# A change to a kernel

A Trainium2 kernel in raw Bass. Each change is traced through the code before it is run; then its result is given, and at the end why.

## The inputs

From the reference program:

~~~python
kernel_name = 'mk_seq_postln_d1_jaxref_r8_4b2c8f'
~~~

The reference program's inputs, by name, type and shape:

~~~text
L0_attn_hidden: float32 [4, 1024, 128]
L0_attn_norm1_w: float32 [128]
L0_attn_norm2_w: float32 [128]
L0_attn_g_wq: float32 [128, 128]
L0_attn_g_kv_down: float32 [128, 32]
L0_attn_g_k_up: float32 [32, 32]
L0_attn_g_v_up: float32 [32, 32]
L0_attn_g_wo: float32 [128, 128]
L0_attn_l_wq: float32 [128, 128]
L0_attn_l_wk: float32 [128, 32]
L0_attn_l_wv: float32 [128, 32]
L0_attn_l_wo: float32 [128, 128]
L0_ffn_sg_w: float32 [256, 128]
L0_ffn_su_w: float32 [256, 128]
L0_ffn_sd_w: float32 [128, 256]
L0_ffn_router_w: float32 [8, 128]
L0_ffn_routing_bias: float32 [8]
L0_ffn_wg: float32 [8, 256, 128]
L0_ffn_wu: float32 [8, 256, 128]
L0_ffn_wd: float32 [8, 128, 256]
~~~

## The kernel

This version passes the check below. Parts that the changes do not touch are left out, as marked.

~~~python
from contextlib import ExitStack
import concourse.bass as bass
from concourse import mybir
F32 = mybir.dt.float32
U32 = mybir.dt.uint32
F16 = mybir.dt.float16
ALU = mybir.AluOpType
ACT = mybir.ActivationFunctionType
AX = mybir.AxisListType
P = 128
D = 128
HEADS, GROUPS, HD = 16, 4, 8
REP = HEADS // GROUPS
B, S = 4, 1024
TPB = S // P
TILES = B * TPB
WINDOW = 32
CT = 4
# ... lines 19 to 23 left out
VW = 32
EXPERTS, FF = 8, 256
UNITS = (1 + EXPERTS) * FF // P
WEIGHTS = 2 * FF + FF // P * D
EXPERT_LOADS, GLOBAL_LOADS, LOCAL_LOADS = 5, 5, 5
RMS_EPS, LN_EPS = 1e-6, 1e-5
BANK = 512
def nth(steps, name):
    return steps.index(name) + 1
LAYERS = 2
SLOT_COLS = 2 * BANK
RING_SLOTS, PROB_SLOTS = 2, 6
SIDES = 2
LAG, SHUT_LAG, BAND_LAG, MASK_AT = 2, 4, 4, 2
KEYS = 32
BLOCKS_OF_KEYS = S // KEYS
GAIN = 2.0 ** 11
PARTS = 2
QUARTERS = PARTS * PARTS
TURNED = REP + 1
TURNS = 3
LOCAL_STEPS = 2
LAST_LOCALS = 4
# ... lines 47 to 53 stand in the diff
SHARE_CHUNKS = (4, 2, 2)
SHARE_TILES = tuple(CT * n for n in SHARE_CHUNKS)
TILES_SO_FAR = tuple(sum(SHARE_TILES[:n + 1]) for n in range(SHARES))
SHARE_FIRST = (0,) + TILES_SO_FAR[:-1]
POSITIONS = 2 * TILES + EXPERTS
SHARE_ENDS = tuple(2 * tiles - EXPERTS for tiles in TILES_SO_FAR[:-1]) + (POSITIONS,)
SHARE_BEGINS = (0,) + SHARE_ENDS[:-1]
SHARE_POSITIONS = tuple(end - begin for begin, end in zip(SHARE_BEGINS, SHARE_ENDS))
READY_POSITIONS = tuple(SHARE_BEGINS[FINAL] + EXPERTS * (part + 1) for part in range(FINAL)) + (POSITIONS,)
CAPACITY = TILES
X_BLOCKS = EXPERTS * CAPACITY + EXPERTS
LISTS = tuple(EXPERTS * (part + 1) for part in range(SHARES))
LATE = CHUNKS - 2
TO_ROW, FIRST_EXPERT, GAIN_AT, WEIGHT = range(D, D + 4)
ROW = D + 4
SCAN, ENDS = 8, 16
SHIFTS = tuple(tuple(2 ** n for n in range(6) if 2 ** n < tiles) for tiles in SHARE_TILES)
END_SHIFTS = tuple(tuple(2 ** n for n in range(6) if 2 ** n < entries) for entries in LISTS)
ROUTE = [(0, "route_add"), (1, "route_stats"), (2, "route_moments"), (4, "route_power"), (8, "route_token"), (10, "route_turn"), (12, "route_move"), (14, "route_logits"), (15, "route_bias")]
CHOOSE = [(17, "choose_exp"), (18, "choose", "prob"), (19, "choose", "first"), (20, "choose", "second"),
          (21, "choose", "third"), (22, "choose", "weights"), (23, "choose_rank"), (24, "choose", "totals"), (25, "choose", "scan"),
          (26, "choose", "slots"), (27, "choose", "slot1"), (28, "choose", "slot2"), (29, "choose", "blocks"),
          (30, "choose", "ends"), (31, "choose", "starts"), (32, "choose", "past"), (33, "choose", "rows"),
# ... lines 77 to 79 left out
INSIDE = [CHOOSE + SEND,
          CHOOSE[:1] + [(17, "choose", "prob"), (17, "choose", "first"), (20, "choose", "second"), (20, "choose", "third"),
                        (26, "choose", "weights"), (28, "choose_rank"), (34, "choose", "totals"), (34, "choose", "scan"),
                        (35, "choose", "slots"), (35, "choose", "slot1"), (36, "choose", "slot2")]
          + [(46 + i, "send", i) for i in range(SENT_INSIDE)]]
ROUTE_AT = {0: 172, 1: 188, 2: 210, 3: 0, 4: 0, 5: 0}
P_DVE = [["one_plus", "prob", "top1", "is1", "place1", "first1", "mark", "pick1", "others",
         "top2", "is2", "place2", "first2", "pick2", "picks", "total", "inverse", "weight2", "gain", "weight1",
         "totals", "earlier", *(f"scan{n}" for n in SHIFTS[part]), "slot", "slot_start", "base", "chosen1", "slot1",
         "chosen2", "slot2", "index1", "index2", "over", *(["avail"] if part else []),
         *(["early_left", "early_more", "early_first", "second_from"] if part else ["fresh"]),
         *(["mid_left", "mid_first", "third_from"] if part == FINAL else []), *(["rest"] if part else []),
         *(["early_over", "early"] if part < FINAL else []),
         *(f"ends{n}" for n in END_SHIFTS[part]), "start", "gap", "jump", "past", "leap", "block", "place", "row",
         "owners", "expert", "weights_at", "table", *(["clipped", "newly"] if part < FINAL else []),
         *(["taken_first", "taken_rest"] if 0 < part < FINAL else [])] for part in range(SHARES)]
LOCAL_OFFSETS = {3: [2], 4: [2], 5: [2, 6], 6: [2, 6], 7: [2, 6]}
LOCAL_INSIDE = {(b, qt): offsets for b in range(1, B) for qt, offsets in LOCAL_OFFSETS.items()} | {(B - 1, TPB - 1): [2, 6, 10, 14]}
PAUSES = {(1, 3, CT): 38}
CHUNK_ORDER = [(0, 0, 0), (0, 0, 1), (0, 1, 0), (0, 1, 1), (1, 0, 0), (0, 2, 0), (1, 0, 1), (0, 2, 1),
               (1, 1, 0), (0, 3, 0), (1, 1, 1), (0, 3, 1), (1, 2, 0), (1, 2, 1), (1, 3, 0), (1, 3, 1)]
PREPARE = [(0, "square"), (2, "sum"), (3, "invert"), (4, "refine"), (5, "scale"), (8, "turn_tokens"),
           (9, "move_tokens"), (11, "project", 0), (12, "rotate", 0), (14, "project", 1), (15, "rotate", 1),
           (16, "add"), (17, "turn_values"), (18, "move_values"), (18, "square_heads"), (20, "sum_heads"),
           (21, "invert_heads"), (22, "normalise"), (23, "split_heads"), (25, "pair_parts"),
           (28, "turn_parts", 2), (29, "move_parts", 2), (31, "turn_parts", 0), (32, "move_parts", 0),
           (32, "spread_keys"), (34, "turn_parts", 1), (35, "move_parts", 1)]
PREPARE_STEPS, PREPARE_VALUES = 36, 18
# ... lines 108 to 113 stand in the diff
BAND_AT, REPEAT_BAND_AT = -36, -31
ROUTE_CONSTANTS_AT, ROUTE_MADE = 20, 11
CONSTANT_NAMES = ("rank", "numbers", "regions", "first_slots", "origins", "origins_twice", "origins_thrice", "multiples")
CONSTANT_SIZES = (EXPERTS, max(SHARE_POSITIONS), EXPERTS, EXPERTS, EXPERTS + 1, 2 * EXPERTS + 1, 3 * EXPERTS + 1, EXPERTS * (CAPACITY + 1))
CONSTANTS = sum(CONSTANT_SIZES)
CLEAR_ROWS_EVERY, ROWS_CLEARED = 8, EXPERTS + 1
BAND_STEPS = 17
FILLED = {0: (1, 0), 1: (1, 1), 3: (2, 0)}
FILL_PAIRS = [c * CT // 2 + pair for c in FILLED for pair in range(CT // 2)]
FILLS = len(FILL_PAIRS)
FILL_BUFFERS = 4
FILL = [(6, "fill_gate", 0), (7, "fill_gated", 0), (12, "fill_hidden", 0), (15, "fill_gate", 1), (16, "fill_gated", 1),
        (18, "fill_gate", 2), (19, "fill_gate", 3), (19, "fill_hidden", 1), (20, "fill_down", 0), (21, "fill_down", 1),
        (22, "fill_gated", 2), (23, "fill_gated", 3), (23, "fill_moved", 0), (23, "fill_moved", 1), (24, "fill_gate", 4),
        (25, "fill_gated", 4), (26, "fill_hidden", 2), (27, "fill_hidden", 3), (32, "fill_gate", 5), (33, "fill_gated", 5),
        (33, "fill_hidden", 4), (34, "fill_hidden", 5), (36, "fill_added", 0), (37, "fill_added", 1)]
FILL_END = [(1, "fill_down", 2), (1, "fill_down", 3), (1, "fill_moved", 2), (1, "fill_moved", 3), (2, "fill_down", 4),
            (2, "fill_down", 5), (2, "fill_moved", 4), (2, "fill_moved", 5), (8, "fill_added", 2), (8, "fill_added", 3),
            (8, "fill_added", 4), (8, "fill_added", 5)]
class Steps:
    def __init__(self, engine, steps, semaphore, value):
        self.engine, self.steps, self.semaphore, self.value = engine, steps, semaphore, value
    def __call__(self, name, instruction, *operands):
        before = self.value(nth(self.steps, name) - 1)
# ... lines 138 to 142 left out
def choice_tiles(sb):
# ... lines 144 to 146 left out
    v["logits"] = [sb(f"route_logits{part}", [P, SHARE_TILES[part], EXPERTS]) for part in range(SHARES)]
# ... lines 148 to 155 left out
def choose(dve, st, v, part, p_dve, ranked, stage):
    step = Steps(dve, P_DVE[part], p_dve, lambda n: n)
    tiles, positions, begin, entries = SHARE_TILES[part], SHARE_POSITIONS[part], SHARE_BEGINS[part], LISTS[part]
# ... lines 159 to 169 left out
    of_stage = slice(begin, begin + positions)
# ... lines 171 to 180 left out
    if stage == "prob":
# ... lines 182 to 184 left out
    if stage == "first":
# ... lines 186 to 191 left out
    if stage == "second":
# ... lines 193 to 196 left out
    if stage == "third":
# ... lines 198 to 200 left out
    if stage == "totals":
        step("totals", dve.tensor_copy, scan[0][:, SCAN:SCAN + tiles, :], ranked[1])
        step("earlier", dve.tensor_copy, slot, ranked[0])
    if stage == "scan":
# ... lines 205 to 207 left out
    if stage == "slots":
# ... lines 209 to 211 left out
    if stage == "slot1":
# ... lines 213 to 216 left out
    if stage == "slot2":
        step("index1", dve.tensor_copy, index[:, of_part, 0], slot1)
        step("index2", dve.tensor_copy, index[:, of_part, 1], slot2)
    if stage == "blocks":
# ... lines 221 to 242 left out
    if stage == "ends":
# ... lines 244 to 246 left out
    if stage == "starts":
# ... lines 248 to 251 left out
    if stage == "past":
# ... lines 253 to 256 left out
    if stage == "rows":
# ... lines 258 to 260 left out
    if stage == "experts":
# ... lines 262 to 269 left out
            if part:
                for n, name in enumerate(("taken_first", "taken_rest")):
                    step(name, dve.tensor_tensor, taken[:, 0:EXPERTS], taken[:, 0:EXPERTS],
                         newly[:, n * EXPERTS:(n + 1) * EXPERTS], ALU.add)
    if stage == "weights":
        step("total", dve.tensor_tensor, total, top1, top2, ALU.add)
        step("inverse", dve.reciprocal, total, total)
        step("weight2", dve.tensor_tensor, marked[:, of_part, WEIGHT], top2, total, ALU.mult)
        step("gain", dve.tensor_tensor, top1, top1, top2, ALU.subtract)
        step("weight1", dve.tensor_tensor, marked[:, of_part, GAIN_AT], top1, total, ALU.mult)
def slot_order():
    order, step, local = [], 0, iter((1, b, qt) for b in range(B) for qt in range(TPB))
    banks, lodging = {}, {}
    def add_local(bank, host=None):
        nonlocal step
        tile = next(local)
        step += PAUSES.get(tile, 0)
        order.append((tile, None, None, step))
        if host is None:
            banks[tile] = bank
        else:
            lodging[tile] = host
    for j, (b, qt) in enumerate((b, qt) for b in range(B) for qt in range(TPB)):
        start, inside = step, list(LOCAL_INSIDE.get((b, qt), []))
# ... lines 294 to 300 stand in the diff
                order.append(((0, b, qt), kt, pair, step))
                step += 1
    left = B * TPB - sum(len(v) for v in LOCAL_INSIDE.values())
    for i in range(left):
        add_local(SIDES + i - (left - SIDES) if i >= left - SIDES else (j + 1 + i) % 2)
        step += 1 if i >= left - LAST_LOCALS else LOCAL_STEPS
    assert next(local, None) is None
    return order, banks, lodging
def attention_layers(nc, st):
    x, ident, ident_half, band, select = (st[k] for k in ("x", "ident", "ident_half", "band", "select"))
    order, banks, lodging = slot_order()
    chunk_number = {chunk: k for k, chunk in enumerate(CHUNK_ORDER)}
    ROUTED = [(2, n * CT // TPB, n % (TPB // CT)) for n in range(LATE)]
    chunk_number.update({chunk: k for k, chunk in enumerate(ROUTED)})
    local_number = {chunk: k for k, chunk in enumerate(c for c in CHUNK_ORDER if c[0] == 1)}
    weighed_in = []
    for n, (tile, kt, pair, step) in enumerate(order):
        if kt is None:
            weighed_in.append((step + BAND_LAG, 0, n, tile, kt))
        elif pair:
            diagonal = kt == tile[2]
            weighed_in.append((step + (SHUT_LAG if diagonal else LAG), diagonal, n - 1, tile, kt))
    weighed_in.sort()
    first_step, last_step, tile_last = {}, {}, {}
    for when, _, _, tile, _ in weighed_in:
        host = lodging.get(tile, tile)
        first_step.setdefault(host, when)
        last_step[host] = tile_last[tile] = when
    hosts = list(last_step)
    hosts.sort(key=last_step.get)
    USES = len(hosts)
    members = [[host] + [tile for tile in lodging if lodging[tile] == host] for host in hosts]
    position = {tile: u for u in range(USES) for tile in members[u]}
    place_of = {tile: k for u in range(USES) for k, tile in enumerate(members[u])}
    members_so_far = [sum(len(members[v]) for v in range(u + 1)) for u in range(USES)]
    adds_so_far = [sum(1 + (len(members[v]) > 1) for v in range(u + 1)) for u in range(USES)]
    bank_of = [banks[host] for host in hosts]
    first_weighed = {u: first_step[host] for u, host in enumerate(hosts)}
    last_weighed = {u: last_step[host] for u, host in enumerate(hosts)}
    slots = [(tile, kt, pair) for tile, kt, pair, _ in order]
    slot_step = [step for _, _, _, step in order]
    weighings = [(tile, kt, n) for _, _, n, tile, kt in weighed_in]
    weigh_at, firsts, lasts, tile_weighed = {}, {}, {}, {}
    for w, (when, _, _, tile, _) in enumerate(weighed_in):
        weigh_at.setdefault(when, []).append(w)
        firsts.setdefault(position[tile], w)
        lasts[position[tile]] = w
        tile_weighed[tile] = w + 1
    for u in range(USES):
        assert weighings[firsts[u]][0] == hosts[u]
    N = len(slots)
    score_at = {s: n for n, s in enumerate(slot_step)}
    shut_at = {s + MASK_AT: n for n, s in enumerate(slot_step) if slots[n][1] == slots[n][0][2]}
    banded_at = {s + MASK_AT: n for n, s in enumerate(slot_step) if slots[n][1] is None}
    shut_number = {n: k for k, n in enumerate(shut_at.values())}
    banded_number = {n: k for k, n in enumerate(banded_at.values())}
    weighing_of = {}
    for w, (tile, kt, n) in enumerate(weighings):
        weighing_of[n] = w
        if kt is not None:
            weighing_of[n + 1] = w
    ot_at, ot_last, ot_free = [], [None] * TURNED_TILES, []
    for u in range(USES):
        at = ot_at[-1] + len(members[u - 1]) if u else 0
        at = at if at + len(members[u]) <= TURNED_TILES else 0
        held = [ot_last[k] for k in range(at, at + len(members[u])) if ot_last[k] is not None]
        ot_at.append(at)
        ot_free.append(max(held) + 1 if held else 0)
# ... lines 369 to 375 stand in the diff
    for u in sorted(range(USES), key=first_weighed.get):
        before[u] = next((v for v in sorted(range(USES), key=first_weighed.get, reverse=True)
                          if bank_of[v] == bank_of[u] and first_weighed[v] < first_weighed[u]), None)
        assert before[u] is None or added_step[before[u]] <= first_weighed[u], (hosts[u], hosts[before[u]])
        assert not ot_free[u] or added_step[ot_free[u] - 1] <= last_weighed[u]
    chosen_after = {sum(SHARE_CHUNKS[:part + 1]) - 1: part for part in range(FINAL)}
    part_of_chunk = [part for part in range(SHARES) for _ in range(SHARE_CHUNKS[part])]
    def stages_beside(starts, route_starts=()):
        beside = {}
        for k, start in enumerate(route_starts):
            for when, *stage in ROUTE + (INSIDE[chosen_after[k]] if k in chosen_after else []):
                beside.setdefault(start + when, []).append((ROUTED[k], *stage))
        for chunk, start in zip(CHUNK_ORDER, starts):
            for when, *stage in PREPARE:
                if stage[0] in ("turn_values", "move_values", "spread_keys") and not chunk[0]:
                    continue
                beside.setdefault(start + when, []).append((chunk, *stage))
        return beside
    def banks_of(starts, route_starts=()):
        bank_for, free_from, beside = {}, [min(starts)] * SIDES, stages_beside(starts, route_starts)
        start_of = dict(zip(CHUNK_ORDER, starts)) | dict(zip(ROUTED, route_starts))
        moved_at = [{tuple(stage): when for when, *stage in PREPARE + ROUTE + (INSIDE[chosen_after[k]] if k in chosen_after else [])}
                    for k in range(LATE)]
        for s in sorted(beside):
            for chunk, *stage in beside[s]:
                if stage[0] not in SIDE_MOVES:
                    continue
                bank = free_from.index(min(free_from))
                if free_from[bank] > s:
                    return None
                k = chunk_number[chunk] if chunk[0] == 2 else 0
                moved = (SIDE_MOVES[stage[0]], *(("totals",) if stage[0] == "choose_rank" else stage[1:]))
                free_from[bank] = start_of[chunk] + moved_at[k][moved] + 1
                bank_for[chunk, *stage] = bank
        return bank_for
    starts = list(FIRST_STARTS)
    for layer, b, c in CHUNK_ORDER[len(starts):]:
        ready = added_step[position[0, b, c * CT + CT - 1]] + 1 if layer else 0
        if layer and b >= 2:
            ready = max(ready, tile_last[1, b - 2, TPB - 1] + 1 - PREPARE_VALUES)
        start = max(starts[-1] + SPACING, ready)
        while banks_of(starts + [start]) is None:
            start += 1
        starts.append(start)
    for chunk, start in zip(CHUNK_ORDER, starts):
        needed = min(slot_step[n] for n, (tile, _, _) in enumerate(slots) if tile[:2] == chunk[:2] and tile[2] // CT == chunk[2])
# ... lines 422 to 428 stand in the diff
    beside, bank_for = stages_beside(starts, route_starts), banks_of(starts, route_starts)
    fills = {}
    for first, entries in ((starts[-1], FILL), (slot_step[N - LAST_LOCALS], FILL_END)):
# ... lines 432 to 437 stand in the diff
    with ExitStack() as ctx:
        def sb(name, shape, dt=F32):
            return ctx.enter_context(nc.sbuf_tensor(name, shape, dt))
        def ps(name, shape, dt=F32):
            return ctx.enter_context(nc.psum_tensor(name, shape, dt))
        def sem(name):
            return ctx.enter_context(nc.semaphore(name))
        def two(name, shape, dt=F32):
            return [sb(f"{name}{p}", shape, dt) for p in range(2)]
        qs, ks, kd, va, vd = (st[k] for k in ("qs", "ks", "kd", "va", "vd"))
        prob = sb("prob", [P, PROB_SLOTS * SLOT_COLS])
        sums = sb("sums", [P, REP, P // VW, VW])
        rden = sb("rden", [P, REP * P // VW, 1 + LODGERS])
        on = sb("on", [P, 1 + LODGERS, P // VW, REP, HD])
        ot = sb("ot", [P, TURNED_TILES, P])
        ps_s = ps("ps_s", [P, RING_SLOTS * SLOT_COLS])
        ps_v = [ps(f"ps_v{p}", [P, REP, P]) for p in range(2)]
        ps_p = [ps(f"ps_p{p}", [P, BANK]) for p in range(SIDES)]
        def sums_bank(u):
            return ps_v[bank_of[u]][:] if bank_of[u] < 2 else ps_p[bank_of[u] - 2][:].rearrange("p (r q) -> p r q", r=REP)
        def values_of(tile, kb):
            _, b, _ = tile
            first = kb * P + LODGE - place_of[tile] * LODGED
            return st["vd_all"][b % 2][:, first:first + P]
        def scores_at(n, at_col, width):
            first = n % RING_SLOTS * SLOT_COLS + at_col
# ... lines 464 to 467 left out
        def key_blocks(qt):
            blocks = [(4 * qt, 0, 2 * KEYS, 4 * KEYS), (4 * qt + 2, 2 * KEYS, 2 * KEYS, BANK + 8 * KEYS),
                      (4 * qt + 1, KEYS, 2 * KEYS, BANK), (4 * qt + 3, 3 * KEYS, KEYS, 12 * KEYS)]
            return blocks + ([(4 * qt - 1, 0, KEYS, 0)] if qt else [])
        def side_tokens(chunk):
            return ps_p[bank_for[chunk, "turn_tokens"]][:]
        def side_projected(chunk, h):
            return ps_p[bank_for[chunk, "project", h]][:].rearrange("p (t d) -> p t d", t=2)
        def side_values(chunk):
            return ps_p[bank_for[chunk, "turn_values"]][:].rearrange("p (b t d) -> p b t d", b=4, t=CT)
        def side_parts(chunk, j):
            return ps_p[bank_for[chunk, "turn_parts", j]][:].bitcast(F16).rearrange("p (r n) -> p r n", n=2 * P)
# ... lines 480 to 496 left out
        scored, exped, shut, banded, weighed = (sem(n) for n in ("scored", "exped", "shut", "banded", "weighed"))
# ... lines 498 to 511 left out
        R_STEPS = (["sum"] + [f"stats{t}" for t in range(CT)] + [f"moments{t}" for t in range(CT)]
# ... lines 513 to 516 left out
        def after(engine, semaphore, value):
            if value > 0:
                engine.wait_ge(semaphore, value)
# ... lines 520 to 527 left out
        def side_route(chunk):
            return ps_p[bank_for[chunk, "route_turn"]][:]
# ... lines 530 to 534 left out
        def fill_scores(n):
            return ps_s[:, n % RING_SLOTS * SLOT_COLS:(n % RING_SLOTS + 1) * SLOT_COLS]
# ... lines 537 to 545 left out
        def side_logits(chunk):
            return ps_p[bank_for[chunk, "route_logits"]][:, 0:CT * EXPERTS].rearrange("p (t e) -> p t e", e=EXPERTS)
        def side_ranks(chunk):
            tiles = SHARE_TILES[part_of_chunk[chunk_number[chunk]]]
            return ps_p[bank_for[chunk, "choose_rank"]][:, 0:2 * tiles * EXPERTS].rearrange(
                "p (k t e) -> p k t e", k=2, e=EXPERTS)
        def batch_weighed(layer, b):
            return max(tile_weighed[layer, b, qt] for qt in range(TPB))
        def batch_scored(b):
            return max(n for n, (tile, _, _) in enumerate(slots) if tile[1] == b) + 1
# ... lines 556 to 560 left out
        def at_every_step(attend, stages):
            for s in STEPS_ALL:
                attend(s)
                for chunk, name, *where in beside.get(s, []):
                    if name in stages:
                        stages[name](chunk, chunk_number[chunk], *where)
                for name, n in fills.get(s, []):
# ... lines 568 to 571 left out
        def _(sp):
# ... lines 573 to 586 left out
            for k, chunk in enumerate(ROUTED):
                after(sp, r_dve, route_value(k - 1, "sum"))
# ... lines 589 to 591 left out
        def _(pool):
            newest, sent = [], [0] * FINAL
            def issued(semaphore, value):
                newest[:] = [(semaphore, value)]
            def square(chunk, k):
                layer, b, c = chunk
                if layer:
                    pool.wait_ge(added, adds_so_far[position[0, b, c * CT + CT - 1]])
# ... lines 600 to 603 left out
                after(pool, xt_turned, k)
# ... lines 605 to 612 left out
            def add(chunk, k):
                pool.wait_ge(rope, rope_value(k, 1, "sine_odd"))
                after(pool, norm, norm_value(k - 1, "normed"))
                pool.tensor_tensor(roped[:], roped[:], tsin[:], ALU.add).then_inc(roped_ready, 1)
                issued(roped_ready, k + 1)
            def square_heads(chunk, k):
                pool.wait_ge(roped_ready, k + 1)
                after(pool, split, SPLITS * k)
# ... lines 621 to 630 left out
            def spread_keys(chunk, k):
# ... lines 632 to 635 left out
                pool.wait_ge(*newest[0])
                for part in range(FINAL):
                    after(pool, st["dispatched"][part], sent[part])
# ... lines 639 to 672 left out
            def set_block_ones(p):
                pool.wait_ge(blocks_zeroed, 3 * (p + 1))
                pool.wait_ge(*newest[0])
# ... lines 676 to 679 left out
            def shut_later(n):
                pool.wait_ge(exped, n + 1)
# ... lines 682 to 716 left out
            def fill_hidden(n):
                pool.wait_ge(fill_silus, n + 1)
                pool.wait_ge(fill_ups, n + 1)
                after(pool, fill_downs, n - FILL_BUFFERS + 1)
# ... lines 721 to 750 left out
        def _(act):
            def invert(chunk, k):
                act.wait_ge(summed, SUM * k + 2)
                after(act, xn_ready, k)
# ... lines 755 to 765 left out
            def attend(s):
# ... lines 767 to 773 left out
                if s not in score_at:
                    return
                n = score_at[s]
# ... lines 777 to 779 left out
                act.activation(probs_at(n, 0, SLOT_COLS), scores_at(n, 0, SLOT_COLS), ACT.Exp,
                               scale=HD ** -0.5 / GAIN ** 2).then_inc(exped, 1)
            def route_move(chunk, k):
# ... lines 783 to 785 left out
                else:
                    after(act, r_logits, k)
# ... lines 788 to 792 left out
            def fill_gated(n):
# ... lines 794 to 796 left out
                after(act, fill_hiddens, n - FILL_BUFFERS + 1)
# ... lines 798 to 800 left out
            def fill_moved(n):
                act.wait_ge(fill_downs, n + 1)
                if not n:
                    act.wait_ge(weighed, weighing_of[N - LAST_LOCALS - 1] + 1)
# ... lines 805 to 809 left out
        def _(dve):
# ... lines 811 to 827 left out
            def move_tokens(chunk, k):
# ... lines 829 to 833 left out
                after(dve, projected, 2 * k)
                dve.tensor_scalar(xt[:], side_tokens(chunk), st["norm_w"][chunk[0]][:], None, ALU.mult
                                  ).then_inc(xt_ready, 1)
            def rotate(chunk, k, h):
# ... lines 838 to 841 left out
                after(dve, norm, norm_value(k - 1, "normed"))
# ... lines 843 to 857 left out
                if layer:
                    after(dve, values_turned, local_number[chunk])
# ... lines 860 to 891 left out
            def split_heads(chunk, k):
                dve.wait_ge(norm, norm_value(k, "normed"))
                after(dve, turned, TURNS * k)
# ... lines 895 to 898 left out
            def move_parts(chunk, k, j):
# ... lines 900 to 903 left out
                if j == TURNS - 1:
                    if layer:
                        after(dve, keys_out, GROUPS * local_number[chunk])
# ... lines 907 to 917 left out
            def heads_of(u):
                count = len(members[u])
# ... lines 920 to 923 left out
                after(dve, heads_turned, u)
# ... lines 925 to 929 left out
                after(dve, y_ready, ot_free[u])
                dve.transpose(ot[:, ot_at[u]:ot_at[u] + count, :].rearrange("p k q -> p (k q)"),
                              on[:, 0:count].rearrange("p k b r d -> p (k b r d)")).then_inc(heads_turned, 1)
            def add_tokens(u):
                dve.wait_ge(y_ready, u + 1)
                count = len(members[u])
                for first, end in [(0, 1), (1, count)][:1 + (count > 1)]:
                    _, b, qt = members[u][first]
                    of = x[:, b * TPB + qt:b * TPB + qt + end - first, :]
                    dve.tensor_tensor(of, of, sums_bank(u)[:, first:end, :], ALU.add).then_inc(added, 1)
            def band_of(n):
                if not banded_number[n]:
                    dve.wait_ge(band_made, BAND_STEPS)
                dve.wait_ge(exped, n + 1)
                dve.tensor_tensor(probs_at(n, 0, SLOT_COLS), probs_at(n, 0, SLOT_COLS), band[:], ALU.mult
                                  ).then_inc(banded, 1)
            sums_at = {last_weighed[u]: u for u in range(USES)}
            assert len(sums_at) == USES
            def attend(s):
                if s in banded_at:
                    band_of(banded_at[s])
                if s in project_at:
                    add_tokens(project_at[s])
# ... lines 953 to 957 left out
            def route_add(chunk, k):
                _, b, c = chunk
                dve.wait_ge(added, adds_so_far[position[1, b, c * CT + CT - 1]])
                dve.wait_ge(r_loaded, 16 * (k + 1))
                of = x[:, tiles_of(chunk), :]
                route_step(k)("sum", dve.tensor_tensor, of, of, r_in[:], ALU.add)
# ... lines 964 to 984 left out
            def choose_stage(chunk, k, stage):
                part = chosen_after[k]
                if stage == "prob":
                    dve.wait_ge(p_exped[part], 1)
                if stage == "totals":
                    dve.wait_ge(p_ranked[part], 1)
                    dve.wait_ge(route_made, ROUTE_MADE)
                ranked = [side_ranks(chunk)[:, n] for n in range(2)] if stage == "totals" else None
                choose(dve, st, choice, part, p_dve[part], ranked, stage)
            at_every_step(attend, {"sum": sum_squares, "refine": refine_tokens, "move_tokens": move_tokens,
# ... lines 995 to 999 left out
        def _(pe):
# ... lines 1001 to 1005 left out
            def turn_tokens(chunk, k):
                pe.wait_ge(xn_ready, k + 1)
                take_side(bank_for[chunk, "turn_tokens"], xt_ready, k + 1)
# ... lines 1009 to 1011 left out
            def project_tokens(chunk, k, h):
# ... lines 1013 to 1017 left out
                take_side(bank_for[chunk, "project", h], rope, rope_value(k, h, "values"))
# ... lines 1019 to 1023 left out
            def turn_values(chunk, k):
# ... lines 1025 to 1027 left out
                take_side(bank_for[chunk, "turn_values"], values_out, GROUPS * (local_number[chunk] + 1))
# ... lines 1029 to 1032 left out
            def turn_parts(chunk, k, j):
                pe.wait_ge(paired, PAIRINGS * (k + 1))
                take_side(bank_for[chunk, "turn_parts", j], parts_out, turn_value(k, j))
# ... lines 1036 to 1041 left out
                        for r in range(REP):
                            last = pe.transpose(side_parts(chunk, j)[:, r, t * P:(t + 1) * P],
                                                pairs[:, 2 * j + t, r].rearrange("p g i d -> p (g i d)"), ident_half[:])
                last.then_inc(turned, 1)
            def route_turn(chunk, k):
                pe.wait_ge(r_dve, route_value(k, TOKEN))
                take_side(bank_for[chunk, "route_turn"], r_moved, k + 1)
                for t in range(CT):
                    last = pe.transpose(side_route(chunk)[:, t * P:(t + 1) * P], x[:, tiles_of(chunk).start + t, :], ident[:])
                last.then_inc(r_turned, 1)
            def route_logits(chunk, k):
                pe.wait_ge(r_moved, k + 1)
                if not k:
                    pe.wait_ge(st["experts_loaded"], 16 * EXPERT_LOADS)
                take_side(bank_for[chunk, "route_logits"], r_dve, route_value(k, "logit"))
                for t in range(CT):
                    last = pe.matmul(side_logits(chunk)[:, t, :], routed_tokens(k)[:, t, :], st["w_router"][:], start=True, stop=True)
                last.then_inc(r_logits, 1)
            def choose_rank(chunk, k):
                pe.wait_ge(route_made, ROUTE_MADE)
                part = chosen_after[k]
                picks = choice["picks"][:, 0:SHARE_TILES[part], :]
                pe.wait_ge(p_dve[part], picked(part, "picks"))
# ... lines 1065 to 1071 stand in the diff
                    chunk = (layer, b, qt // CT)
# ... lines 1073 to 1079 stand in the diff
                    blocks = key_blocks(qt)
                    for m, (kb, at_query, width, at_col) in enumerate(blocks):
                        first = qt * P + at_query
                        last = pe.matmul(scores_at(n, at_col, REP * width).rearrange("p (r q) -> p r q", r=REP),
                                         kd[b % 2][:, kb, :], qs[b % QUERY_BATCHES][:, :, first:first + width], start=True,
                                         stop=True)
                    last.then_inc(scored, 1)
                    return
                for j in range(2):
                    g = 2 * pair + j
                    rows = slice(g * KEYS, (g + 1) * KEYS)
                    last = pe.matmul(scores_at(n, j * BANK, BANK).rearrange("p (r q) -> p r q", r=REP),
                                     ks[b % QUERY_BATCHES][rows, kt * P:(kt + 1) * P], qs[b % QUERY_BATCHES][rows, :, qt * P:(qt + 1) * P],
                                     start=True, stop=True)
                last.then_inc(scored, 1)
            def weigh(w):
                tile, kt, n = weighings[w]
                layer, b, qt = tile
                u = position[tile]
                bank = sums_bank(u)
                if layer:
                    pe.wait_ge(banded, banded_number[n] + 1)
                elif kt == qt:
                    pe.wait_ge(shut, shut_number[n + 1] + 1)
                else:
                    pe.wait_ge(exped, n + 2)
                if qt % CT == 0 and (kt == qt or layer):
                    chunk = (layer, b, qt // CT)
# ... lines 1108 to 1111 left out
                if u == USES - LAST_LOCALS:
# ... lines 1113 to 1115 left out
                elif w == firsts[u] and before[u] is not None:
                    pe.wait_ge(added, adds_so_far[before[u]])
                if layer:
                    blocks = key_blocks(qt)
# ... lines 1120 to 1129 left out
                last.then_inc(weighed, 1)
            def project_heads(u):
                pe.wait_ge(heads_turned, u + 1)
                for k, (layer, _, _) in enumerate(members[u]):
                    last = pe.matmul(sums_bank(u)[:, k, :], ot[:, ot_at[u] + k, :], st["wo"][layer][:], start=True, stop=True)
                last.then_inc(y_ready, 1)
            def fill_gate(n):
                if not n:
                    pe.wait_ge(exped, N - LAST_LOCALS)
                after(pe, fill_ups, n - RING_SLOTS + 1)
                for f in range(2 * FF // P):
                    last = pe.matmul(fill_scores(n)[:, f * 2 * P:(f + 1) * 2 * P], weights[:, f * P:(f + 1) * P], fill_tokens(n),
                                     start=True, stop=True)
                last.then_inc(fill_gates, 1)
            def fill_down(n):
                pe.wait_ge(fill_hiddens, n + 1)
                if not n:
                    pe.wait_ge(added, adds_so_far[USES - LAST_LOCALS - 1])
                after(pe, fill_moves, n - 1)
                hidden = fill_hidden_to[n % FILL_BUFFERS].rearrange("p (f t n) -> p f t n", f=2, t=2)
                for t in range(2):
                    for f in range(2):
                        at_col = 2 * FF + f * D
                        last = pe.matmul(fill_sums(n)[:, t, :], hidden[:, f, t, :], weights[:, at_col:at_col + D], start=f == 0,
# ... lines 1154 to 1161 stand in the diff
                    weigh(w)
            at_every_step(attend, {"turn_tokens": turn_tokens, "project": project_tokens, "turn_values": turn_values,
                                   "turn_parts": turn_parts, "route_turn": route_turn, "route_logits": route_logits,
                                   "choose_rank": choose_rank, "fill_gate": fill_gate, "fill_down": fill_down})
PAIRS = POSITIONS // 2
SHARE_PAIRS = tuple(end // 2 for end in SHARE_ENDS)
READY_PAIRS = tuple(end // 2 for end in READY_POSITIONS)
RING = 8
GROUP = 4
SHARED_FIRST = [8, 9, 10, 11]
SHARED_LAST = [12, 13, 14, 15, 4, 5]
SEQUENCE = ([("shared", j) for j in SHARED_FIRST] + [("routed", m) for m in range(PAIRS)] + [("shared", j) for j in SHARED_LAST])
ROUTED_AT = {m: n for n, (kind, m) in enumerate(SEQUENCE) if kind == "routed"}
SHARED_AT = {j: n for n, (kind, j) in enumerate(SEQUENCE) if kind == "shared"}
MARKED_AT = {ROUTED_AT[m] + 2: m // GROUP for m in range(0, PAIRS, GROUP)}
LATE_BEGIN, LATE_AT = 1, 4
PICK_AT = {1: {"blocks": 4, "ends": 4, "starts": 5, "past": 5, "rows": 6, "experts": 6},
           2: {"prob": 8, "first": 8, "second": 9, "third": 9, "weights": 9, "totals": 11, "scan": 11, "slots": 11, "slot1": 12,
               "slot2": 12, "blocks": 13, "ends": 14, "starts": 15, "past": 16, "rows": 17, "experts": 18}}
TURN_AT = {c: SHARED_AT[c * CT // 2] - 3 if c * CT // 2 in SHARED_LAST else SHARED_FIRST.index(c * CT // 2) // 2 - 1
           for c in range(LATE) if c not in FILLED} | {c: LATE_AT + c - LATE for c in range(LATE, CHUNKS)}
LOGITS_AT = LATE_AT + 2
GATHERED_AT = {0: 34, 1: 36, 3: 38, 4: 40, 2: 41, 5: 42, 6: 46, 7: 47}
LAST = 2
IN_TIME = [f for f, when in GATHERED_AT.items() if f not in FILLED and when <= SHARED_AT[2 * f] + LAST]
END_AT = {f: SHARED_AT[2 * f + 1] + LAST if f in IN_TIME else when + 1 for f, when in GATHERED_AT.items()}
# ... lines 1188 to 1192 left out
def expert_phase(nc, ins, out, st):
# ... lines 1194 to 1200 left out
    LATE_STEPS = (["sum"] + [f"stats{t}" for t in range(LATE_TILES)] + [f"moments{t}" for t in range(LATE_TILES)]
                  + ["var_eps", "shift", "logit"])
    with ExitStack() as ctx:
# ... lines 1204 to 1247 left out
        results = sorted(END_AT, key=END_AT.get)
        powers = results
        def after(engine, semaphore, value):
            if value > 0:
                engine.wait_ge(semaphore, value)
        def part_of(m):
            return sum(m >= end for end in SHARE_PAIRS)
        def group_of(m):
            return sum(m >= end for end in READY_PAIRS)
# ... lines 1257 to 1260 left out
        def routed_before(n):
            return sum(kind == "routed" for kind, _ in SEQUENCE[:max(n, 0)])
# ... lines 1263 to 1266 left out
        def beside(n):
            return n > ROUTED_AT[PAIRS - 1] and n % 2 == 1
        def y_of(n):
            return ps_h[:].rearrange("p f t n -> p (f t n)")[:, 0:2 * D].rearrange("p (t d) -> p t d", d=D) if beside(n) else ps_y[:]
        def y_before(n):
            return max([k for k in range(n) if beside(k) == beside(n)], default=-1)
        def turned_at(step):
            return [c for c, when in TURN_AT.items() if when == step]
        TURNED = sorted(TURN_AT, key=TURN_AT.get)
        block = ctx.enter_context(nc.Block())
        @block.sync
        def _(sp):
# ... lines 1279 to 1287 left out
            for m in range(PAIRS):
                if m % GROUP == 0:
                    after(sp, p_dve[part_of(m)], picked(part_of(m), "row"))
# ... lines 1291 to 1294 left out
                after(sp, rows_turned, m - RING + 1)
                after(sp, marks_read, len(MARKS) * ((m - RING) // GROUP + 1))
# ... lines 1297 to 1343 left out
        def _(act):
            def silu(n):
                act.wait_ge(gates, n + 1)
                after(act, hiddens, n - 1)
                act.activation(gated[n % 2][:], gate(n), ACT.Silu).then_inc(silus, 1)
            def move_rows(m):
                act.wait_ge(rows_turned, m + 1)
                after(act, gates, ROUTED_AT[m] - 1)
# ... lines 1352 to 1355 left out
            def move_hidden(n):
                act.wait_ge(h_turned, SEQUENCE[n][1] + 1)
                after(act, downs, n - 1)
# ... lines 1359 to 1364 left out
            def normed(f):
                place = results.index(f)
                act.wait_ge(f_dve[f], nth(END, "shift"))
                after(act, out_stored[place % RESULTS], 16 * (place // RESULTS))
# ... lines 1369 to 1378 left out
            for step in STEPS:
# ... lines 1380 to 1392 left out
                for f in [f for f, when in END_AT.items() if when + END_STEPS[f] == step]:
# ... lines 1394 to 1396 left out
        def _(dve):
# ... lines 1398 to 1407 left out
            def multiply(n):
                dve.wait_ge(silus, n + 1)
                if routed(n):
                    after(dve, h_turned, routed_before(n - 1))
                    to = hidden[n % 2][:]
                else:
                    after(dve, downs, n - 1)
# ... lines 1415 to 1456 left out
            for n in STEPS:
# ... lines 1458 to 1463 left out
                if n == LATE_BEGIN:
                    dve.wait_ge(x_loaded, 16)
                    late_step()("sum", dve.tensor_tensor, x[:, late, :], x[:, late, :], x_in[:], ALU.add)
# ... lines 1467 to 1479 left out
                for part, stage in [(part, stage) for part, at in PICK_AT.items() for stage, when in at.items() if when == n]:
                    if stage == "prob":
                        dve.wait_ge(p_exped[part], 1)
                    if stage == "totals":
                        dve.wait_ge(p_ranked[part], 1)
                    choose(dve, st, choice, part, p_dve[part], [ps_r[:, 1 + k] for k in range(2)], stage)
                for f in [f for f, when in GATHERED_AT.items() if when == n]:
                    combine(f, n)
                for f in [f for f, when in END_AT.items() if when == n]:
# ... lines 1489 to 1492 left out
                for f in [f for f, when in END_AT.items() if when + END_STEPS[f] - 1 == n]:
# ... lines 1494 to 1497 left out
        def _(pe):
# ... lines 1499 to 1510 left out
            def gate_up(n):
# ... lines 1512 to 1516 left out
                after(pe, hiddens, n - 1)
# ... lines 1518 to 1526 left out
            def turn_hidden(n):
                pe.wait_ge(hiddens, n + 1)
                after(pe, h_moved, SEQUENCE[n][1])
# ... lines 1530 to 1540 left out
            def turn_tokens(c):
# ... lines 1542 to 1546 left out
            def down(n):
# ... lines 1548 to 1552 left out
                after(pe, y_out, y_before(n) + 1)
                if beside(n):
# ... lines 1555 to 1563 left out
            for c in turned_at(-1):
                turn_tokens(c)
            for n in STEPS:
# ... lines 1567 to 1574 left out
                for part in [part for part, at in PICK_AT.items() if at.get("weights", -2) + 1 == n]:
# ... lines 1576 to 1585 left out
                for c in turned_at(n):
                    if c >= LATE:
                        pe.wait_ge(l_tokens, CT * (c - LATE + 1))
                    turn_tokens(c)
# ... lines 1590 to 1644 left out
def program(nc, ins, out):
    with ExitStack() as ctx:
# ... lines 1647 to 1676 left out
        for name, size in names.items():
# ... lines 1678 to 1698 left out
def kernel(**inputs):
# ... lines 1700 to 1702 left out
    a = {k.replace("L0_attn_", "").replace("L0_ffn_", ""): np.asarray(v) for k, v in inputs.items()}
# ... lines 1704 to 1729 left out
    arrays = {f"in_{k}": np.ascontiguousarray(v) for k, v in arrays.items()}
    nc = bacc.Bacc("TRN2", target_bir_lowering=False, num_devices=1)
    ins = {k[3:]: nc.dram_tensor(k, v.shape, mybir.dt.from_np(v.dtype), kind="ExternalInput").ap()
           for k, v in arrays.items()}
# ... lines 1734 to 1736 left out
~~~

## The check

Each version is built for the chip and then run in the instruction-level simulator with its race detector on. The run must end, and the outputs must be finite and agree with the reference within bounds. A version can fail by a data race, a semaphore race, a deadlock, NaN or inf, wrong values, a read of memory that it has not written, or a refusal by the build. The simulator fills memory that was never written with NaN and refuses most reads of bytes that still belong to an earlier tile. The race detector takes semaphore waits and drains, with what follows from them, as order. Queue order serves between TensorE's matmuls and transposes, except in the row-tile case below; on another engine it does not order a compute instruction's write after an earlier compute instruction's read, whatever the distance. It also counts as data races, when nothing orders them, two engines on one PSUM bank and 32-partition quadrant, reads included; two matmuls from different row tiles of one tiling mode into one bank and quadrant; and two Pool instructions in which different Q7 cores both read or both write the same 16 partitions, the cores being counted from each operand's start partition. A wait on an engine's compute instruction covers its earlier compute instructions. Most reads of SBUF or PSUM bytes last written under another tensor's name are refused, padding included.

## Change 1, to the kernel above

~~~diff
--- before.py
+++ after.py
@@ -47,7 +47,7 @@
 LODGERS, LODGED = 2, HD + 1
 TURNED_TILES = LODGERS + 2
 LODGE = (LODGERS * LODGED + KEYS - 1) // KEYS * KEYS
-POST, LAST_POST = 3, 2
+POST, LODGERS_POST, LAST_POST = 3, 5, 2
 VALUE_BATCHES, QUERY_BATCHES = 3, 3
 SHARES = 3
 FINAL = SHARES - 1
@@ -108,6 +108,9 @@
 SIDE_MOVES = {"turn_tokens": "move_tokens", "project": "rotate", "turn_values": "move_values", "turn_parts": "move_parts",
               "route_turn": "route_move", "route_logits": "route_bias", "choose_rank": "choose"}
 SPACING = 14
+SIDE_WORK = {"turn_tokens": 0.5, "project": 1, "turn_values": 0.5, "turn_parts": 0.5, "route_turn": 0.5, "route_logits": 0.5,
+             "choose_rank": 0.5}
+TOGETHER_BEHIND = 1
 FIRST_STARTS = (-37, -16)
 CLEAR_VALUES_AT, CLEAR_BLOCKS_AT = {-33: 1, -32: 2}, {-31: 0, -15: 1}
 ONES_AT, BLOCK_ONES_AT = {-20: 1, -18: 2}, {-6: 0, -4: 1}
@@ -294,7 +297,7 @@
         banks[0, b, qt] = j % 2
         for kt in [qt] + list(range(qt)):
             if inside and step - start >= inside[0]:
-                add_local((j + 1) % 2, (0, b, qt) if len(inside) <= LODGERS else None)
+                add_local((j + 1) % 2, (0, b, qt) if len(LOCAL_INSIDE[b, qt]) <= LODGERS else None)
                 inside.pop(0)
                 step += 1
             for pair in range(2):
@@ -369,7 +372,7 @@
         ot_last[at:at + len(members[u])] = [u] * len(members[u])
     project_at, added_step = {}, []
     for u in range(USES):
-        begin = max(last_weighed[u] + (LAST_POST if u >= USES - LAST_LOCALS else POST), added_step[-1] + 1 if u else 0)
+        begin = max(last_weighed[u] + (LAST_POST if u >= USES - LAST_LOCALS else LODGERS_POST if len(members[u]) > 1 else POST), added_step[-1] + 1 if u else 0)
         project_at[begin] = u
         added_step.append(begin)
     before = {}
@@ -422,7 +425,7 @@
         assert start + PREPARE_STEPS <= needed, (chunk, start, needed)
     route_starts = []
     for k, (_, b, c) in enumerate(ROUTED):
-        start = max(ROUTE_AT[k], added_step[position[1, b, c * CT + CT - 1]] + 1)
+        start = max(ROUTE_AT[k], added_step[position[1, b, c * CT + CT - 1]] + 1, route_starts[-1] + ROUTE[-1][0] + 1 if k else 0)
         while banks_of(starts, route_starts + [start]) is None:
             start += 1
         route_starts.append(start)
@@ -432,6 +435,12 @@
         for when, *stage in entries:
             fills.setdefault(first + when, []).append(stage)
     STEPS_ALL = range(min(beside), max(max(beside), max(fills), added_step[-1]) + 1)
+    side_work = {s: sum(SIDE_WORK.get(stage[1], 0) for stage in beside.get(s, [])) + 2 * sum(weighings[w][1] is None for w in weigh_at.get(s, []))
+                 + (len(members[project_at[s]]) / 2 if s in project_at else 0) + (s in banded_at) / 2 for s in STEPS_ALL}
+    scores_in = {}
+    for s, n in score_at.items():
+        together = slots[n][2] == 1 and side_work[s - 2] >= TOGETHER_BEHIND
+        scores_in.setdefault(s - together, []).append(n)
     ROPE = ["cosine", "sine_even", "sine_odd", "values"]
     NORM = ["head_sum", "head_mean", "head_square", "head_product", "head_factor", "head_scale", "normed"]
     SUM, SPLITS, PAIRINGS = 6, PARTS, 3
@@ -1065,7 +1074,7 @@
                 take_side(bank_for[chunk, "choose_rank"], p_dve[part], picked(part, "earlier"))
                 pe.matmul(side_ranks(chunk)[:, 0], st["earlier"][:], picks, start=True, stop=True)
                 pe.matmul(side_ranks(chunk)[:, 1], st["ones"][:], picks, start=True, stop=True).then_inc(p_ranked[part], 1)
-            def score(n):
+            def score(n, newest):
                 tile, kt, pair = slots[n]
                 layer, b, qt = tile
                 if qt % CT == 0 and (kt == qt and pair == 0 or kt is None):
@@ -1073,7 +1082,7 @@
                     pe.wait_ge(parts_out, TURNS * (chunk_number[chunk] + 1))
                     if layer:
                         pe.wait_ge(keys_out, GROUPS * (local_number[chunk] + 1))
-                after(pe, exped, n - RING_SLOTS + 1)
+                after(pe, exped, newest - RING_SLOTS + 1)
                 if n == N - LAST_LOCALS:
                     pe.wait_ge(fill_ups, FILLS)
                 if layer:
@@ -1154,8 +1163,8 @@
                                          stop=f == 1)
                 last.then_inc(fill_downs, 1)
             def attend(s):
-                if s in score_at:
-                    score(score_at[s])
+                for n in scores_in.get(s, []):
+                    score(n, scores_in[s][-1])
                 if s in project_at:
                     project_heads(project_at[s])
                 for w in weigh_at.get(s, []):
~~~

### Trace

1. Hunks in order.
 - `LODGERS_POST = 5` is added beside `POST = 3`.
 - `SIDE_WORK` and `TOGETHER_BEHIND` are Python numbers.
 - `slot_order` decides lodging from `len(LOCAL_INSIDE[b, qt])` instead of the shrinking `inside`. This touches `lodging`, `banks`, and through them `ps_v`, `ot` and `added`.
 - `begin` uses `LODGERS_POST` for uses with lodgers, which moves `project_at` and `added_step`.
 - `route_starts` gains a floor of previous start + 16.
 - `side_work` and `scores_in` choose pair-1 scores to issue one step early.
 - `score(n, newest)` waits on `exped` by the newest slot of its step. This touches `ps_s`.
 - PE's `attend` loops over `scores_in`.

2. Lodging. Every list but one has one or two offsets, so `len(LOCAL_INSIDE[b, qt]) <= 2` holds as before. The exception is (3, 7) with [2, 6, 10, 14]. The old test saw 4, 3, 2, 1 and lodged the last two; the new one lodges none. All four locals get bank (31+1)%2 = 0, and host (0,3,7) is on bank 1. USES grows from 40 to 42 (32 + 4 + 6 left over).

3. Steps of that tile, relative to its start T. Diagonal at 0,1; local at 2; pairs 3,4 and 5,6; local at 7; 8,9; local at 10; 11,12 and 13,14; local at 15; 16,17 and 18,19; end 20. Locals are weighed 4 later: 6, 11, 14, 19. The host's last weighing is 19+2 = 21. Batches begin at 0, 72, 152 and 232, so T = 294.

4. Does the bank assert `added_step[before[u]] <= first_weighed[u]` hold on bank 0? Use (0,3,6) has three members, last weighed T+1, added T+6. Local 1 is first weighed at T+6: equal, allowed. Locals are then added at 9, 14, 17, 22; the next ones are first weighed at 11, 14, 19. All hold. Leftover i=0 is weighed at 24 ≥ 22. Host (0,3,7), now one member, is added at 24, and leftover i=1 on bank 1 is weighed at 26.

5. The pause of 38 belongs to (1,3,4), which is leftover i=2, as the sequence of locals is unchanged. It lands at step T+62 = 356. Its weighing is 360, the following ones 361, 362, 363, all after i=0 (added T+27) and i=1 (T+29). Last weighings are all distinct, so `assert len(sums_at) == USES` holds.

6. Is equality in step 4 a deadlock? PE at step 300 runs `project_heads` of (0,3,6) before `weigh`, since `attend` orders them so. DVE's `add_tokens` needs `y_ready`, which that projection raises. PE then meets `pe.wait_ge(added, adds_so_far[before[u]])`. DVE has only stages up to step 299 ahead of it, which need earlier PE work. No cycle.

7. Batch turns with post 5. Host (0,b,7) ends at E, last weighed E+1, added E+6. Tile qt=0 is weighed at E+5 on the other bank. qt=1 shares the host's bank: its diagonal and kt=0 are both weighed at E+7 ≥ E+6. qt=2 is first weighed at E+11, after qt=0's add at E+8. These hold.

8. The `ot` assert. `TURNED_TILES` is 4. Three-member uses always restart at 0, and consecutive ones end at least 16 steps apart against a post of 5. After (0,b,7) at slots 0..2, qt=0 takes 3 and qt=1 takes 0, last weighed E+7 against E+6. In the last tile local 1 takes 3, local 2 takes 0 (T+6 ≤ T+11), and host (0,3,7) takes 3 (T+9 ≤ T+21). `after(dve, y_ready, ot_free[u])` orders the reuse.

9. Does the two-step delay break `start + PREPARE_STEPS <= needed`? Starts are -37, -16, 0, 14, 28, 42, 77, 91, 105, 119, 159, 173, 187, 239, 260, 319, before any bank shift. (1,1,1): added 158, start 159, end 195, its first local is at 200. (1,2,1): added 238, 239+36 = 275 against 280. (1,3,0): 260+36 = 296 against 304. (1,3,1): host (0,3,7) added 318, 319+36 = 355 against 356. The last is tight, but no other prepared chunk overlaps 319. The old host use also ended at T+21 with post 3, giving the same start. The gaps that set side banks (14, 28, 21 between 239 and 260) equal the former ones, where 237 and 258 stood. The assert closes.

10. Routes. The floor keeps route k's first stage past route k-1's `route_bias` at +15, which suits the k-ordered counters. Chunk 3 begins from 239, chunk 4 from 285, chunk 5 from 309, apart from bank shifts. `banks_of` raises a start until both side banks fit, and PE's `take_side` uses the resulting map; its body is left out.

11. `side_work`: entries of `beside` are (chunk, name, ...), so `stage[1]` is the name. `weighings[w][1]` is kt. The lookup `side_work[s - 2]` happens only for pair 1, where s ≥ 1, so at least -1, inside a range starting near -37. No KeyError.

12. Order inside `scores_in`. Pair 0 and pair 1 have consecutive steps because `add_local` comes before the pair loop. Pair 0 stays at s-1, pair 1 is appended after it there, and the next slot is at s+1 or later. PE scores still issue in n order, so `scored` counts keep their meaning for ACT.

13. Is the ring safe? With RING_SLOTS 2 and newest = n, both scores wait `exped >= n-1`, so slots up to n-2 are read. Slot n-1 needed n-2; the wait is stronger. Slot n overwrites the two banks of n-2, whose exp is counted. For n=1: value 0, no wait. For n=3: exped ≥ 2. The row tiles of pairs 0 and 1 write different banks, and bank reuse passes through that exp, so no row-tile conflict as stated in the Trainium skill's PSUM page.

14. Can the earlier wait hang? PE at s-1 needs ACT's exp of n-2, ACT step s-2 at the latest. That slot was scored earlier on PE. ACT's other attend waits are left out; with six probability slots, reuse concerns slot n-8, weighed no later than s-8+1+4 = s-3, already issued on PE. ACT stages before that exp are from steps up to s-3. No cycle appears.

15. Operands of the early score: `ks` and `qs` are covered by the `parts_out` wait on pair 0 of the chunk's first diagonal, which precedes it on PE. Weighings still wait `exped` n+2 or `shut`. Score counts used for buffer release are unchanged in meaning.

16. Weighing. No fault was met. The riskiest new access is the early pair-1 score into `ps_s`, closed by `after(pe, exped, newest - RING_SLOTS + 1)`; next is bank 0's four local uses, closed by the `added` wait at `firsts[u]`. Residual doubt lies in left-out side-bank lines under the shifted schedule. The forecast is a pass.

Verdict before the run: it passes the check (chance of passing: 87 in 100).

### Result

The version passed the check. It also gave the right result on a Trainium2 chip.

## Why change 1 passed

A near version deadlocked:

~~~text
DeadlockException: Deadlock detected!
simulate(): machine quiescent with 12 timeline(s) still parked — deadlock:
  Core 0: DVE waits for an instruction of its own.
  Core 0: DVE is stuck at I-3089 (TensorTensor, kernel.py:140): r_dve (Sem164) is 29 and must be >= 30. DVE I-3089 (TensorTensor, kernel.py:140) would add 1, but DVE is stuck at it; 60 more instructions would add to it.
  Core 0: PE is stuck at I-5840 (EventSemaphore, just before kernel.py:1038): paired (Sem156) is 36 and must be >= 39. PL I-515 (TensorCopy, kernel.py:626) would add 1, but PL is stuck at it; 11 more instructions would add to it.
[cut]
~~~

From that version to this one (the hunks that bear on the fault; 5 others are left out):

~~~diff
--- before.py
+++ after.py
@@ -423,5 +426,5 @@
     route_starts = []
     for k, (_, b, c) in enumerate(ROUTED):
-        start = max(ROUTE_AT[k], added_step[position[1, b, c * CT + CT - 1]] + 1)
+        start = max(ROUTE_AT[k], added_step[position[1, b, c * CT + CT - 1]] + 1, route_starts[-1] + ROUTE[-1][0] + 1 if k else 0)
         while banks_of(starts, route_starts + [start]) is None:
             start += 1
~~~

The easy place to break is the DVE order of successive route chunks. All routes share one counter, `r_dve`, and each DVE step waits for the count of the step before it. So route k's "sum" must sit in the DVE queue after route k-1's last step, placed by `(15, "route_bias")`.

The near version took `start = max(ROUTE_AT[k], added_step[...] + 1)` alone, raised only when `banks_of` found no side bank. Nothing kept one route clear of the previous one.

Its message says `r_dve` is 29 and must be 30. 29, the stuck instruction and 60 more make 90, which over `LATE` = 6 routes is 15 each. Only route 2's first step waits for 30, so the stuck `TensorTensor` is route 2's "sum", with route 1's last step queued behind it: "DVE waits for an instruction of its own". PE's wait on `paired` is likely downstream.

`ROUTE_AT` gives 188 and 210. From the starts in step 9, both side banks are taken at steps 201, 202, 204 and 205, so `banks_of` pushes route 1 from 188 to 196. Its `route_bias` then falls at 211, behind route 2's "sum" at 210. At 195 both would fall in step 210, where `stages_beside` lists route 1 first. The floor `route_starts[-1] + ROUTE[-1][0] + 1` makes 16 the minimum. The rule comes from the code and the message: a counter stepped in route order needs queue order to match. Of the differing lines, only the floor is printed; it moves route 2's start from 210 to 212.

The trace in hindsight. The forecast was right. Step 10 decided it: the floor "past route k-1's `route_bias` at +15, which suits the k-ordered counters" is the real protection, though the trace neither followed the deadlock without it nor ranked it as a risk in step 16. Recounted: 42 uses, T = 294, the starts in step 9 from 77 on, route bounds 239, 285 and 309, and the `exped` waits of step 13. Step 10 rested on the omitted body of `take_side`, and step 14 on ACT's omitted attend waits. The pass settles the trace's doubt over side banks under the shifted schedule, and the tight start 319 against 356, for this build.

To carry over. When a schedule change can shift stages that share one in-order semaphore counter on one engine, check that each group's first step is queued after the previous group's last, including after bank conflicts push starts later.
